# A change to a kernel

A Trainium2 kernel in raw Bass. Each change is traced through the code before it is run; then its result is given, and at the end why.

## The inputs

From the reference program:

~~~python
kernel_name = 'mk_xattn_seq_d1_seqx_r2_80a393'
~~~

The reference program's inputs, by name, type and shape:

~~~text
x: float32 [16, 512, 512]
ctx_1024: float32 [16, 512, 512]
L0_xattn_Wq: float32 [512, 512]
L0_xattn_bq: float32 [512]
L0_xattn_Wk: float32 [512, 512]
L0_xattn_bk: float32 [512]
L0_xattn_Wv: float32 [512, 512]
L0_xattn_bv: float32 [512]
L0_xattn_Wo: float32 [512, 512]
L0_xattn_bo: float32 [512]
L0_xattn_ln1_g: float32 [512]
L0_xattn_ln1_b: float32 [512]
L0_xattn_W1: float32 [512, 2048]
L0_xattn_b1: float32 [2048]
L0_xattn_W2: float32 [2048, 512]
L0_xattn_b2: float32 [512]
L0_xattn_ln2_g: float32 [512]
L0_xattn_ln2_b: float32 [512]
~~~

## The kernel

This version passes the check below. Parts that the changes do not touch are left out, as marked.

~~~python
import numpy as np
import concourse.bass as bass
from concourse import mybir
from contextlib import ExitStack
F32 = mybir.dt.float32
F32R = mybir.dt.float32r
BF16 = mybir.dt.bfloat16
U32 = mybir.dt.uint32
U16 = mybir.dt.uint16
F16 = mybir.dt.float16
ALU = mybir.AluOpType
ACT = mybir.ActivationFunctionType
AX_X = mybir.AxisListType.X
P = 128
HEADS = 16
MASKED = -1e30
LN_EPS = 1e-5
PROB_BITS = 10
NORM_BOUND = 24.0
VALUE_TOP = 16.0
HEAD_TOP = 2.0
ONES = 49152.0
EXPONENT = 0x7F800000
HALF_TOP = 16384.0
SUM_TOP = 8192.0
BACK = 2
class Item:
    def __init__(self, n):
        self.n, self.parity = n, n % 2
def due(window, slot, slots, items, first, span=1):
    for back in range(BACK + 1):
        k = slot + slots * back - first
        if 0 <= k < span and 0 <= window - back < items:
            yield Item(window - back), k
def after_first(steps):
    return [(item, k) for item, k in steps if item.n]
def wait_for(eng, sem, per, item, c):
    if per * item.n + c > 0:
        eng.wait_ge(sem, per * item.n + c)
def side_by_side(first, second, start, pace):
    at = 0
    for _ in first:
        at += 1
        if at > start and (at - start) % pace == 0:
            next(second)
    for _ in second:
        pass
class Bounds:
    def __init__(self, nc, stack, w1, w2, b1, g1, be1):
        def sb(name, shape, dt=F32):
            return stack.enter_context(nc.sbuf_tensor(name, shape, dt))
        def sem(name):
            return stack.enter_context(nc.semaphore(name))
        self.w1, self.w2 = (w.rearrange("r (c n) -> (r c) n", n=512) for w in (w1, w2))
        self.pairs = w2.shape[0] // (2 * P)
        self.mixed_w2 = nc.dram_tensor("mixed_w2", [P, self.pairs, 7, 256], F32, kind="Internal").ap()
# ... lines 57 to 70 left out
        self.rows = nc.dram_tensor("scan_rows", [P, 4], F32, kind="Internal").ap()
# ... lines 72 to 83 left out
    def tiles(self, step):
        w, k = (self.w2, step) if step < self.pairs else (self.w1, step - self.pairs)
        return [w[(2 * k + n) * P:(2 * k + n + 1) * P, :] for n in (1, 0)]
    def column(self, step):
        return 1 if step < self.pairs else 0
def attention(nc, stack, xT, cT, weights, biases, ctx_rows, stored, load_first, load_second, bounds):
    B, D, S = xT.shape
    KT = D // P
    GROUPS = HEADS // 4
    HD = D // HEADS
    QT = S // P
    VW = 2 * HD + 2
    SLOTS = 12 * GROUPS
    SCALE = float(HD) ** -0.5
    PROB_BIAS = PROB_BITS * float(np.log(2.0))
    assert D == S == 512 and HD == 32 and B % 2 == 0 and B > BACK
    LOAD = {"c": (0, 1, 2, 3), "x": (2, 5, 8, 11)}
    LOOK = {"c": (8, 10), "x": (15, 19)}
    TOPS = 20
    SPREAD = 21
    GATHER = 25
    RANGE = 30
    SPLIT = {"c": 35, "x": 47}
    SPLIT_STEP = 3
    LIN = 47
    OUT = LIN + 4
    MAX_AT = LIN + 25
    ROW_AT = MAX_AT + 11
    ST_AT = ROW_AT + 6
    PV_AT = ST_AT + 4
    UNITS = [("v", 0), ("v", 1), ("k", 0), ("q", 0), ("v", 2), ("k", 1), ("q", 1), ("v", 3),
             ("k", 2), ("q", 2), ("k", 3), ("q", 3)]
    KQ_INDEX = {u: n for n, u in enumerate(u for u in UNITS if u[0] != "v")}
    GROUP_READY = {t: OUT + 4 * UNITS.index(("q", t)) + 1 for t in range(GROUPS)}
    V_READY = UNITS.index(("v", QT - 1)) + 1
    FIRST_LOADS = LIN + 4 * UNITS.index(("v", QT - 1)) + 5 - SLOTS
    SECOND_LOADS = FIRST_LOADS + 14
    SCAN_LOAD = 16
    SCAN_LOOK = SLOTS + 2
    MIX = SLOTS - 2
    MIX_STORE = SLOTS + 11
    SCANS = 2
    SCALE_STEPS = range(SCAN_LOOK - SLOTS + 12, SCAN_LOOK - SLOTS + 22, 2)
    MAX_UNITS = [(0, (0, 1, 2, 3)), (1, (0, 1)), (1, (2, 3)), (2, (0,)), (2, (1,)), (2, (2,)), (2, (3,)),
                 (3, (0,)), (3, (1,)), (3, (2,)), (3, (3,))]
    NMAX = len(MAX_UNITS)
    ST_UNITS = [((0, 0),), ((1, 0), (3, 3 * P)), ((2, 0),)]
    ST_WIDTH = [4 * P, 4 * P, 2 * P]
    KINDS = ("c", "x")
    WEIGHTS = ("v", "k", "q")
    FIRST_TURN = [(w, j) for j in range(KT) for w in "vc"]
    FIRST_SPLITS = {LIN + 1: "k", LIN + 5: "q"}
    FIRST_X_SPLIT = LIN + 6
    FIRST_STEPS = 16
    RANGE_STEPS = 7
    RANGE_VALUE = 5
    SHARED_MOVES = {(0, 0): range(1, 12, 2), (0, 1): range(1, 12, 2), (B - 1, 2): range(2, 12, 3),
                    (B - 1, 3): range(2, 12, 3)}
    NCHUNK = 2 * KT
    CONSTS = 5 + 3 + 3 + 2
    PROBS = 4
    def sem(name):
        return stack.enter_context(nc.semaphore(name))
    with ExitStack() as place:
        first = place.enter_context(nc.sbuf_tensor("first", [P, len(WEIGHTS), KT, D], F32))
        first_rows_in = place.enter_context(nc.sbuf_tensor("first_rows_in", [P, 2, P, 4], F32))
    with ExitStack() as held:
        def sb(name, shape, dt):
            return held.enter_context(nc.sbuf_tensor(name, shape, dt))
        sb("feed_own", [P, 16384 + 12288 + 12288 + 8192 + 8192 + 2048], mybir.dt.uint8)
        acts = sb("acts", [P, 2, 2, 2, KT, S], F16)
        raw = {"c": sb("raw_c", [P, KT, S], F32), "x": sb("raw_x", [P, KT, S], F32)}
        W = {w: sb(f"w{w}", [P, 2, KT, D], F16) for w in WEIGHTS}
        stage = sb("stage", [P, 2, 2, 2, S], F16)
        scan = sb("scan", [P, KT, D], F32)
        heads_at = sb("heads", [P, GROUPS, 2, 4, S], F16)
        heads = [heads_at[:, (t + 2) % GROUPS, :, :, :] for t in range(GROUPS)]
        probs = sb("probs", [P, PROBS, S], F32)
        prob_hi = sb("prob_hi", [P, 4, S], F16)
        prob_lo = sb("prob_lo", [P, 4, S], F16)
        V = sb("V", [P, 2, QT, HEADS, VW], F16)
        maxima = sb("maxima", [P, 2, QT, 4], F32)
        negmax_parts = sb("negmax_parts", [P, 2, 4, QT], F16)
        rows = sb("rows", [P, 2, 32], F16)
        osum = sb("osum", [P, QT, HD], F32)
        onorm = sb("onorm", [P, 2, QT, 4, HD], F32)
        bias = sb("bias", [P, 2, GROUPS], F32)
        identb = sb("identb", [P, P], BF16)
        mask_q = sb("mask_q", [P, S], BF16)
        mask_q0 = sb("mask_q0", [P, P], BF16)
        mask_k = sb("mask_k", [P, 2, P], BF16)
        mask_k0 = sb("mask_k0", [P, 1, P], BF16)
        first_part = sb("first_part", [P, 2, 4, 2], F32)
        first_top = sb("first_top", [P, 2, 4], F32)
        first_range = sb("first_range", [P, 2, 4], F32)
        bias_part = sb("bias_part", [P, 2], F32)
        weight_top = sb("weight_top", [P, 2, 2], F32)
        weight_power = sb("weight_power", [P, 2, 2], F32)
        weight_least = sb("weight_least", [P, 2], F32)
        weight_scale = sb("weight_scale", [P, 2, 2], F32)
        weight_units = sb("weight_units", [P, 2], F32)
# ... lines 185 to 196 left out
        lin_ps = held.enter_context(nc.psum_tensor("lin_ps", [P, 2, 512], F32))
        max_ps = held.enter_context(nc.psum_tensor("max_ps", [P, 2, 512], F32))
        st_ps = held.enter_context(nc.psum_tensor("st_ps", [P, 2, 512], F32))
        o_ps = held.enter_context(nc.psum_tensor("o_ps", [P, 2, 512], F32))
        misc_end = sb("misc_end", [P, 32], mybir.dt.uint8)
    first_out = nc.dram_tensor("first_out", [2, P, 4], F32, kind="Internal").ap()
    top_rows = nc.dram_tensor("top_rows", [P, 2], F32, kind="Internal").ap()
# ... lines 204 to 227 left out
    max_done = sem("max_done")
    max_passed = sem("max_passed")
    max_read = sem("max_read")
    neg_step = sem("neg_step")
    rows_ready = sem("rows_ready")
    rows_loaded = [sem(f"rows_loaded{i}") for i in range(2)]
    st_done = sem("st_done")
    exp_done = sem("exp_done")
    ph_done = sem("ph_done")
    pl_done = sem("pl_done")
    pv_done = sem("pv_done")
    o_step = sem("o_step")
    o_out = sem("o_out")
    def chunk_of(kind, j):
        return KINDS.index(kind) * KT + j
    def act_part(item, kind, part):
        return acts[:, item.parity, KINDS.index(kind), part, :, :]
    def ranged(item, step):
        if item.n == 0:
            return first_step, 2 * FIRST_STEPS
        return range_step, RANGE_STEPS * (item.n - 1) + step
    def shared(item, t):
        return SHARED_MOVES.get((item.n, t), ())
    def heads_moves(t):
        for part in range(3):
            for i in range(4):
                four = stage[32 * i:32 * i + 32, t % 2, :, :, :].rearrange("p a b n -> p (a b) n")
                pick = (four[:, 0:3:2, :], four[:, 1:3, :], four[:, 0:4:3, :])[part]
                yield heads[t][32 * part:32 * part + 32, :, i, :], pick
    def sync(sp):
        def load(kind, item, j):
            src = {"c": cT, "x": xT}[kind][item.n, j * P:(j + 1) * P, :]
            sp.dma_start(raw[kind][:, j, :], src).then_inc(raw_loaded[kind][j], 16)
        def load_weight(w, j):
            sp.dma_start(first[:, WEIGHTS.index(w), j, :], weights[w][j * P:(j + 1) * P, :]
                         ).then_inc(first_loaded[w][j], 16)
        start = Item(0)
        for j in range(KT):
            load_weight("v", j)
            load("c", start, j)
        for i, w in enumerate("kq"):
            sp.dma_start(bias[:, i, :], biases[w]).then_inc(const_loaded, 16)
        for j in range(KT):
# ... lines 271 to 286 left out
        for window in range(B + BACK):
# ... lines 288 to 354 left out
    def gpsimd(pool):
# ... lines 356 to 360 left out
        pool.wait_ge(consts, 3)
        pool.memset(V[:, :, :, :, 2 * HD:VW], 1.0).then_inc(consts, 1)
        pool.wait_ge(consts, 4)
        pool.affine_select(out=identb[:, :], in_=zeros, compare_op=ALU.not_equal, fill=1.0,
                           base=0, pattern=[[-1, P]], channel_multiplier=1).then_inc(consts, 1)
        pool.memset(mask_q[:, 0:S - P], 0.0).then_inc(consts, 1)
        pool.affine_select(out=mask_q[:, S - P:S], in_=zeros, compare_op=ALU.is_gt, fill=MASKED,
                           base=0, pattern=[[-1, P]], channel_multiplier=1).then_inc(consts, 1)
        pool.affine_select(out=mask_q0[:, :], in_=zeros, compare_op=ALU.is_gt, fill=MASKED,
                           base=0, pattern=[[-1, P]], channel_multiplier=1).then_inc(consts, 1)
        for tile, n in ((mask_k, 2), (mask_k0, 1)):
            for i in range(n):
                pool.affine_select(out=tile[:, i, :], in_=zeros, compare_op=ALU.is_gt, fill=MASKED,
                                   base=0, pattern=[[1, P]], channel_multiplier=-1).then_inc(consts, 1)
        pool.wait_ge(consts, CONSTS - 2)
        pool.memset(mask_q0[0:1, 0:1], 0.0).then_inc(consts, 1)
        pool.memset(mask_k0[0:1, :, 0:1], 0.0).then_inc(consts, 1)
        for window in range(B + BACK):
            for s in range(SLOTS):
                for item, k in due(window, s, SLOTS, B, ST_AT, SLOTS):
                    w = ST_WIDTH[k % 3]
                    wait_for(pool, ph_done, SLOTS, item, k + 1)
                    wait_for(pool, pv_done, SLOTS, item, k + 1 - 4)
                    pool.tensor_tensor(prob_lo[:, k % 4, 0:w], probs[:, k % PROBS, 0:w],
                                       prob_hi[:, k % 4, 0:w], ALU.subtract).then_inc(pl_done, 1)
                for n, (out, in0, op, in1) in enumerate(((4, 0, ALU.add, 1), (5, 2, ALU.add, 3), (6, 1, ALU.add, 2),
                                                         (0, 0, ALU.subtract, 2), (3, 3, ALU.subtract, 1))):
                    for item, _ in due(window, s, SLOTS, B, MIX + 3 * n):
                        if item.n >= bounds.pairs:
                            continue
                        block = scan[:, :, :].rearrange("p i (h n) -> p (i h) n", n=256)
                        if n == 0:
                            for i in range(SCANS):
                                wait_for(pool, bounds.loaded[i], 16, item, 16)
                        if n == 3:
                            wait_for(pool, bounds.seen, 1, item, 1)
                        if n >= 3:
                            wait_for(pool, bounds.mixed, 5, item, 3)
                        pool.tensor_tensor(block[:, out, :], block[:, in0, :], block[:, in1, :], op
                                           ).then_inc(bounds.mixed, 1)
                yield
    def scalar(act):
        def split(item, kind, j):
            wait_for(act, raw_loaded[kind][j], 16, item, 16)
            act.wait_ge(*ranged(item, 3))
            act.activation(act_part(item, kind, 0)[:, j, :], raw[kind][:, j, :], ACT.Copy,
                           scale=inverse[:, item.n % 3, KINDS.index(kind):KINDS.index(kind) + 1]).then_inc(hi_done, 1)
        def split_weight(w, j):
            i, column = (1, 0) if w == "q" else (0, "kv".index(w))
            act.wait_ge(first_loaded[w][j], 16)
            act.wait_ge(first_step, FIRST_STEPS * i + 10)
            act.activation(W[w][:, 0, j, :], first[:, WEIGHTS.index(w), j, :], ACT.Copy,
                           scale=weight_scale[:, i, column:column + 1]).then_inc(w_hi, 1)
        def split_first_c(j):
            act.wait_ge(raw_loaded["c"][j], 16)
            act.wait_ge(first_step, FIRST_STEPS)
            act.activation(acts[:, 0, 0, 0, j, :], raw["c"][:, j, :], ACT.Copy, scale=inverse[:, 0, 0:1]
                           ).then_inc(hi_done, 1)
        for w, j in FIRST_TURN:
# ... lines 420 to 423 left out
        for window in range(B + BACK):
            for s in range(SLOTS):
# ... lines 426 to 431 left out
                for n, (kind, t) in enumerate(UNITS):
                    for item, _ in due(window, s, SLOTS, B, OUT + 4 * n):
                        wait_for(act, lin_step, SLOTS, item, 4 * n + 4)
                        if kind == "v":
                            wait_for(act, pv_done, SLOTS, item, 1 - SLOTS)
                            act.activation(V[:, item.parity, t, :, HD:2 * HD],
                                           lin_ps[:, n % 2, :].rearrange("p (h d) -> p h d", d=HD), ACT.Copy
                                           ).then_inc(v_hi, 1)
                            continue
                        i = "kq".index(kind)
                        wait_for(act, heads_loaded[(t - 2) % GROUPS], 192, item, 192 if t > 1 else 0)
                        act.wait_ge(*ranged(item, 7))
                        act.activation(stage[:, t % 2, 1 - i, 0, :], lin_ps[:, n % 2, :],
                                       ACT.Identity, bias=act_bias[:, item.n % 3, i, t:t + 1]).then_inc(kq_hi, 1)
                for t in range(GROUPS):
                    for item, _ in due(window, s, SLOTS, B, GROUP_READY[t]):
                        if shared(item, t):
                            wait_for(act, lin_out, len(UNITS), item, UNITS.index(("q", t)) + 1)
                            wait_for(act, st_done, SLOTS, item, 12 * t + 12 - SLOTS)
                        for n, (dst, src) in enumerate(heads_moves(t)):
                            if n in shared(item, t):
                                act.dma_start(dst, src).then_inc(heads_loaded[t], 16)
                for kind in KINDS:
                    for j in range(KT):
                        for item, _ in after_first(due(window, s, SLOTS, B, SPLIT[kind] + SPLIT_STEP * j)):
                            wait_for(act, lin_step, SLOTS, item, -SLOTS)
                            split(item, kind, j)
                for item, k in due(window, s, SLOTS, B, ST_AT + 1, SLOTS):
                    w = ST_WIDTH[k % 3]
                    wait_for(act, exp_done, SLOTS, item, k + 1)
                    wait_for(act, pv_done, SLOTS, item, k + 1 - 4)
                    act.activation(prob_hi[:, k % 4, 0:w], probs[:, k % PROBS, 0:w], ACT.Copy).then_inc(ph_done, 1)
                for item, k in due(window, s, SLOTS, B, ST_AT, SLOTS):
                    w = ST_WIDTH[k % 3]
                    wait_for(act, st_done, SLOTS, item, k + 1)
                    wait_for(act, pl_done, SLOTS, item, k + 1 - PROBS)
                    at = item.n % 3
                    act.activation(probs[:, k % PROBS, 0:w], st_ps[:, k % 2, 0:w], ACT.Exp, bias=PROB_BIAS,
                                   scale=exp_scale[:, at:at + 1]).then_inc(exp_done, 1)
                yield
    def vector(dve):
        def split(item, kind, j):
            i = KINDS.index(kind)
            wait_for(dve, hi_done, NCHUNK, item, chunk_of(kind, j) + 1)
            dve.scalar_tensor_tensor(out=act_part(item, kind, 1)[:, j, :], in0=raw[kind][:, j, :],
                                     scalar=inverse[:, item.n % 3, i:i + 1], in1=act_part(item, kind, 0)[:, j, :],
                                     op0=ALU.mult, op1=ALU.subtract).then_inc(lo_done, 1)
        def split_weight(w, j):
            i, column = (1, 0) if w == "q" else (0, "kv".index(w))
            dve.wait_ge(w_hi, WEIGHTS.index(w) * KT + j + 1)
            dve.scalar_tensor_tensor(out=W[w][:, 1, j, :], in0=first[:, WEIGHTS.index(w), j, :],
                                     scalar=weight_scale[:, i, column:column + 1], in1=W[w][:, 0, j, :],
                                     op0=ALU.mult, op1=ALU.subtract).then_inc(w_lo, 1)
        def first_look(i, column, half, loaded, tile):
            for one in loaded:
                dve.wait_ge(one, 16)
            dve.tensor_reduce(first_part[:, i, column, half:half + 1],
                              tile[:, 2 * half:2 * half + 2, :].rearrange("p i n -> p (i n)"), AX_X, ALU.max,
                              apply_absolute_value=True).then_inc(first_seen[i], 1)
        def first_bias(i):
            dve.wait_ge(const_loaded, 32)
            dve.tensor_reduce(first_part[:, i, 2, 0:1], bias[:, i, :], AX_X, ALU.max,
                              apply_absolute_value=True).then_inc(first_seen[i], 1)
        def first_join(i, looks):
            dve.wait_ge(first_seen[i], looks)
            dve.tensor_reduce(first_top[:, i, :], first_part[:, i, :, :], AX_X, ALU.max).then_inc(first_step, 1)
# ... lines 498 to 626 left out
        for window in range(B + BACK):
            for s in range(SLOTS):
# ... lines 629 to 655 left out
                for h in range(HEADS):
                    t, i = h // 4, h % 4
                    o = o_ps[:, h % 2, 0:QT * VW].rearrange("p (q w) -> p q w", w=VW)
                    for item, _ in due(window, s, SLOTS, B, PV_AT + 3 * h + 3):
                        wait_for(dve, pv_done, SLOTS, item, 3 * h + 3)
                        wait_for(dve, o_out, HEADS, item, h)
                        dve.tensor_reduce(osum[:, :, :],
                                          o[:, :, 0:2 * HD].rearrange("p q (c d) -> p q d c", c=2),
                                          AX_X, ALU.add).then_inc(o_step, 1)
                        dve.reciprocal(o[:, :, 2 * HD], o[:, :, 2 * HD]).then_inc(o_step, 1)
                    for item, _ in due(window, s, SLOTS, B, PV_AT + 3 * h + 4):
                        wait_for(dve, o_step, 2 * HEADS, item, 2 * h + 2)
# ... lines 668 to 671 left out
                        dve.tensor_tensor(onorm[:, t % 2, :, i, :], osum[:, :, :],
                                          o[:, :, 2 * HD].unsqueeze(2).to_broadcast([P, QT, HD]), ALU.mult
                                          ).then_inc(o_out, 1)
                for t in range(GROUPS):
                    for item, _ in due(window, s, SLOTS, B, ROW_AT + 12 * t):
# ... lines 677 to 682 left out
                        dve.scalar_tensor_tensor(out=lo, in0=by_head, scalar=-1.0 / ONES, in1=hi,
                                                 op0=ALU.mult, op1=ALU.subtract).then_inc(neg_step, 1)
                        wait_for(dve, neg_step, 2 * GROUPS, item, 2 * t + 2)
                        wait_for(dve, rows_loaded[t % 2], 128, item, 64 * (t // 2))
# ... lines 687 to 709 left out
                for n, (kind, t) in enumerate(UNITS):
                    for item, _ in due(window, s, SLOTS, B, OUT + 4 * n):
                        if kind == "v":
                            wait_for(dve, v_hi, QT, item, t + 1)
                            dve.tensor_tensor(V[:, item.parity, t, :, 0:HD],
                                              lin_ps[:, n % 2, :].rearrange("p (h d) -> p h d", d=HD),
                                              V[:, item.parity, t, :, HD:2 * HD], ALU.subtract
                                              ).then_inc(lin_out, 1)
                            continue
# ... lines 719 to 722 left out
                        dve.scalar_tensor_tensor(out=stage[:, t % 2, 1 - i, 1, :], in0=lin_ps[:, n % 2, :],
                                                 scalar=act_bias[:, item.n % 3, i, t:t + 1],
                                                 in1=stage[:, t % 2, 1 - i, 0, :],
                                                 op0=ALU.add, op1=ALU.subtract).then_inc(lin_out, 1)
                for t in range(GROUPS):
                    for item, k in due(window, s, SLOTS, B, MAX_AT + 12 * t, 12):
                        if k < NMAX:
# ... lines 730 to 742 left out
                            for a, h in enumerate(hs):
                                last = dve.tensor_tensor_reduce(
                                    out=scores[:, a, :], in0=scores[:, a, :], in1=mask_q[:, S - w:S], scale=1.0,
                                    scalar=MASKED, op0=ALU.add, op1=ALU.max, accum_out=maxima[:, t % 2, q, h:h + 1])
                            last.then_inc(max_read, 1)
                if window == B and s in SCALE_STEPS:
                    next(scale_steps)
                yield
    def tensor(pe):
        def scores_for_max(item, t, k):
# ... lines 753 to 761 left out
            for a, i in enumerate(hs):
                last = pe.matmul(max_ps[:, bank, a * w:(a + 1) * w], heads[t][0:96, 0, i, q * P:(q + 1) * P],
                                 heads[t][0:96, 1, i, 0:w], start=(a == 0), stop=(q > 0 and a == len(hs) - 1),
                                 skip_group_check=True)
            if q == 0:
                last = pe.matmul(max_ps[:, bank, :].rearrange("p (h n) -> p h n", n=P), identb[:, :],
                                 mask_q0[:, :].unsqueeze(1).to_broadcast([P, 4, P]), start=False, stop=True,
                                 skip_group_check=True)
            last.then_inc(max_done, 1)
        def linear(window, s):
            for n, (kind, t) in enumerate(UNITS):
                for item, j in due(window, s, SLOTS, B, LIN + 4 * n, 4):
# ... lines 774 to 781 left out
                    for m, (aw, aa) in enumerate(((0, 0), (0, 1), (1, 0))):
                        if kind == "v":
                            last = pe.matmul(lin_ps[:, n % 2, :], act_part(item, side, aw)[:, j, t * P:(t + 1) * P],
                                             W[kind][:, aa, j, :], start=(j == 0 and m == 0),
                                             stop=(j == KT - 1 and m == 2))
                        else:
                            last = pe.matmul(lin_ps[:, n % 2, :], W[kind][:, aw, j, t * P:(t + 1) * P],
                                             act_part(item, side, aa)[:, j, :], start=(j == 0 and m == 0),
                                             stop=(j == KT - 1 and m == 2))
                    last.then_inc(lin_step, 1)
        def maximum_scores(window, s):
            for t in range(GROUPS):
                for item, k in due(window, s, SLOTS, B, MAX_AT + 12 * t, 12):
                    if k < NMAX:
                        scores_for_max(item, t, k)
        def transposed_scores(window, s):
            for item, k in due(window, s, SLOTS, B, ST_AT, SLOTS):
                t, i, c = k // 12, k // 3 % 4, k % 3
                if k % 12 == 0:
                    wait_for(pe, rows_loaded[t % 2], 128, item, 64 * (t // 2 + 1))
                wait_for(pe, exp_done, SLOTS, item, k + 1 - 2)
                for m, (kt, at) in enumerate(ST_UNITS[c]):
                    w = S - kt * P
                    pe.matmul(st_ps[:, k % 2, at:at + w], heads[t][0:98, 1, i, kt * P:(kt + 1) * P],
                              heads[t][0:98, 0, i, kt * P:S], start=(m == 0), stop=False,
                              skip_group_check=True)
        def values(window, s):
            for item, k in due(window, s, SLOTS, B, PV_AT, SLOTS):
                h, c = k // 3, k % 3
                if k == 0:
                    wait_for(pe, lin_out, len(UNITS), item, V_READY)
                if c == 0:
                    wait_for(pe, o_out, HEADS, item, h - 1)
                wait_for(pe, pl_done, SLOTS, item, k + 1)
                for m, (kt, at) in enumerate(ST_UNITS[c]):
                    for q in range(kt, QT):
                        col = at + (q - kt) * P
                        o = o_ps[:, h % 2, q * VW:(q + 1) * VW]
                        v = V[:, item.parity, kt, h, :]
                        pe.matmul(o[:, 0:2 * HD + 1], prob_hi[:, k % 4, col:col + P], v[:, 0:2 * HD + 1],
                                  start=(k % 3 == 0 and q == 0), stop=False, skip_group_check=True)
                        last = pe.matmul(o[:, HD:2 * HD + 1], prob_lo[:, k % 4, col:col + P],
                                         v[:, HD:2 * HD + 1], start=False, stop=(c == 2),
                                         skip_group_check=True)
                last.then_inc(pv_done, 1)
        def masks(window, s):
            for item, k in due(window, s, SLOTS, B, ST_AT, SLOTS):
                unit = ST_UNITS[k % 3]
                tiles = st_ps[:, k % 2, :].rearrange("p (c n) -> p c n", n=P)[:, 0:KT:unit[-1][1] // P or KT, :]
                last = pe.matmul(tiles, identb[:, :], mask_k[:, 0:len(unit), :] if k % 3 else mask_k0[:, :, :],
                                 start=False, stop=True, skip_group_check=True)
                last.then_inc(st_done, 1)
        for window in range(B + BACK):
            for s in range(SLOTS):
                linear(window, s)
                maximum_scores(window, s)
                transposed_scores(window, s)
                masks(window, s)
                values(window, s)
                yield
    programs = Programs(sync, gpsimd, scalar, vector, tensor)
    programs.full_slots = SLOTS * B
    programs.sequences = B
# ... lines 845 to 849 left out
    programs.outputs_staged = [(heads_loaded[t], 192 * B) for t in (2, 3)]
    programs.v_read = (pv_done, SLOTS * (B - 1))
    programs.heads_read = [(st_done, SLOTS * (B - 1) + 12 * (t + 1)) for t in range(GROUPS)]
    programs.probs_read = (pv_done, SLOTS * B)
    programs.lin_read = (lin_out, len(UNITS) * B)
    programs.max_read = (max_read, NMAX * GROUPS * B)
    programs.st_read = (exp_done, SLOTS * B)
    programs.o_read = (o_out, HEADS * B)
    return programs
class Programs:
    def __init__(self, sync, gpsimd, scalar, vector, tensor):
        self.sync, self.gpsimd, self.scalar, self.vector, self.tensor = sync, gpsimd, scalar, vector, tensor
FIRST_VECTORS = ("bo",)
FRONT_VECTORS = ("g1", "be1")
BACK_VECTORS = ("b2", "g2", "be2")
class Early:
    def __init__(self, nc, stack, d):
        self.FIRST, self.RAW, self.U = 4, 6, 2
        with ExitStack() as place:
            def sb(name, shape, dt=F32):
                return place.enter_context(nc.sbuf_tensor(name, shape, dt))
# ... lines 871 to 875 left out
        self.stored = [stack.enter_context(nc.semaphore(f"stored{i}")) for i in range(2)]
        self.raw_loaded = [stack.enter_context(nc.semaphore(f"w_loaded{i}")) for i in range(self.RAW)]
        self.o_loaded = [stack.enter_context(nc.semaphore(f"o_loaded{u}")) for u in range(self.U)]
        self.x_loaded = stack.enter_context(nc.semaphore("x_loaded"))
        self.columns_loaded = stack.enter_context(nc.semaphore("columns_loaded"))
        self.first_loaded = stack.enter_context(nc.semaphore("bo_loaded"))
        self.front_loaded = stack.enter_context(nc.semaphore("front_loaded"))
        self.back_loaded = stack.enter_context(nc.semaphore("back_loaded"))
    def load_blocks(self, sp, u, rows, loaded):
        for b in range(P // 32):
            src = rows.rearrange("(a t) (j b f) -> b t j a f", t=32, f=32, b=P // 32)[b]
            dst = self.o_in[32 * b:32 * b + 32, u, :].rearrange("t (j a f) -> t j a f", f=32, a=P // 32)
            sp.dma_start(dst, src).then_inc(loaded[u], 16)
    def load_tokens(self, sp, ctx_rows, x):
        for u in range(self.U):
            self.load_blocks(sp, u, ctx_rows[u * P:(u + 1) * P, :], self.o_loaded)
        sp.dma_start(self.x_in[:, :, :], x.rearrange("(u p) n -> p u n", p=P)).then_inc(self.x_loaded, 16)
    def load_first(self, sp, ctx_rows, wo):
        for n in range(self.FIRST):
            sp.dma_start(self.raw[:, n, :], wo[n * P:(n + 1) * P, :]).then_inc(self.raw_loaded[n], 16)
        self.load_blocks(sp, 0, ctx_rows[0:P, :], self.o_loaded)
    def load_second(self, sp, ctx_rows, columns):
        self.load_blocks(sp, 1, ctx_rows[P:2 * P, :], self.o_loaded)
        for tile, src in columns:
            sp.dma_start(tile[:, :], src).then_inc(self.columns_loaded, 16)
    def load_vectors(self, sp, vectors, names, loaded):
        for v in names:
            src = vectors[v].rearrange("(a n) -> a n", a=1)
            sp.dma_start(self.vec[v][:, :], src.to_broadcast([P, src.shape[1]])).then_inc(loaded, 16)
    def load_x(self, sp, x):
        src = x[0:self.U * P, :].rearrange("(u p) n -> p u n", p=P)
        sp.dma_start(self.x_in[:, :, :], src).then_inc(self.x_loaded, 16)
def feed(nc, stack, vectors, ctx_rows, x, wo, w1, w2, b1c, bvc, early, out, bounds, before):
    N, D = x.shape
    FF = w1.shape[1]
    KT, FT = D // P, FF // P
    U = early.U
    T = U * P
    CHUNKS = N // T
    SLOTS = FT
    assert early.FIRST == KT
    assert D == 512 and FT == 16 and N % T == 0 and CHUNKS % 2 == 0 and CHUNKS > BACK
    LOAD = 0
    FRONT_LOADS = 1
    BACK_LOADS = 7
    FILL = {0: 5, 1: 5, 2: 5, 3: 5, 8: 5, 9: 5, 10: 5, 11: 5, 12: 5, 13: 5, 14: 5, 15: 5}
    ADD_BO = 2
    OTR = 2
    PROJ = 5
    RES = 6
# ... lines 926 to 932 left out
    STORE = RES2 + 9
    W1Q = FF // 512
    RAW = early.RAW
    PAIRS = FT // 2
    PRODUCTS = 7
    HALVES = ((0, 1, 2, 3), (4, 5, 6))
    HS = 4
    HF = 3
    def sem(name):
        return stack.enter_context(nc.semaphore(name))
# ... lines 943 to 945 left out
    x1_rows = nc.dram_tensor("x1_rows", [T, D], F32, kind="Internal").ap()
    with ExitStack() as held:
        def sb(name, shape, dt=F32):
            return held.enter_context(nc.sbuf_tensor(name, shape, dt))
        def skip(name, nbytes):
            sb(name, [P, nbytes], mybir.dt.uint8)
        Wo = sb("Wo", [P, 2, KT, D], F32R)
        skip("at_early", 12288 + 12288 + 4096 + 4096)
        x1_halves = sb("x1_halves", [P, 2, 2, KT, T], F16)
        block_turned = sb("block_turned", [P, KT, P])
        W1 = sb("W1", [P, 2, KT, FF], F16)
        turned = sb("turned", [P, 2, 2, KT, T], F32R)
        W2 = sb("W2", [P, PAIRS, 2, PRODUCTS, 256], F16)
        bo_row0 = sb("bo_row0", [P, D])
        hf = sb("hf", [P, HF, PRODUCTS + 2, P])
        skip("over_heads", 16384 - 2048 - 13824)
        hs = sb("hs", [P, HS, 2, PRODUCTS, P], F16)
        skip("over_probs", 16384 - 14336)
        x1 = sb("x1", [P, 2, U, D])
# ... lines 965 to 974 left out
        front = held.enter_context(nc.psum_tensor("front", [P, 2, 512], F32))
        h_ps = held.enter_context(nc.psum_tensor("h_ps", [P, 2, 512], F32))
        acc = held.enter_context(nc.psum_tensor("acc", [P, 4, 512], F32))
# ... lines 978 to 1022 left out
    def w1_chunks(f):
        return KT + order.index(("w1", 4 * (f // (FT // W1Q)) + KT - 1)) + 1
    def w2_chunks(p):
        return KT + order.index(("w2", (PRODUCTS * (p + 1) - 1) // 2)) + 1
    def over_w2(n):
        last = 2 * n + 1
        end = 7168 * (last // PRODUCTS) + 512 * (PRODUCTS + last % PRODUCTS + 1)
        parts = ((24576, before.outputs_staged[0]), (24576, before.outputs_staged[1]),
                 (40960, before.heads_read[2]), (49152, before.heads_read[3]))
        return [done for at, done in parts if end > at]
    def split_slot(n):
        return PROJ + (n - KT) * 2 // 3
    def raw_slot(n):
        return raw[:, n % RAW, :]
    def part_of(n, part):
        if n >= KT and order[n - KT][0] == "w2":
            return chunks[n][1][part]
        return chunks[n][1][:, part, :]
    def raw_of(n):
        if n >= KT and order[n - KT][0] == "w2":
            return raw_slot(n).rearrange("p (h n) -> p h n", h=2)
        return raw_slot(n)
    def weights_due(window, slot, behind=0):
        if window <= BACK:
            return [n for n in range(KT, len(chunks)) if split_slot(n) + behind == slot + SLOTS * window]
        return []
    def norm_items(window, slot, steady, first):
        rest = after_first(due(window, slot, SLOTS, CHUNKS, NORM1 + steady))
        return [item for item, _ in (*rest, *due(window, slot, SLOTS, 1, NORM1 + first))]
    def turn_items(window, slot, kind, at):
        rest = after_first(due(window, slot, SLOTS, CHUNKS, at))
        return [item for item, _ in (*rest, *due(window, slot, SLOTS, 1, at + kind))]
    LNS = 2 * U + 4
# ... lines 1056 to 1059 left out
    BV_AT = PROJ - 1
    bv_parts = turned[:, 1, :, :, 0:P]
    def sync(sp):
        def token_rows(a, item):
            return a[item.n * T:(item.n + 1) * T, :]
        for _ in range(KT):
            yield
        for window in range(CHUNKS + BACK):
# ... lines 1068 to 1105 left out
    def gpsimd(pool):
        for _ in range(KT):
            yield
        for window in range(CHUNKS + BACK):
            for s in range(SLOTS):
# ... lines 1111 to 1127 left out
                for item, k in due(window, s, SLOTS, CHUNKS, FFN1 + 2, FT):
                    if k % 2 == 0:
# ... lines 1130 to 1132 left out
                        pool.tensor_tensor(h[:, 3:5, :], h[:, 2:9:6, :], h[:, 0:2, :], ALU.add).then_inc(h_mixed, 1)
                        pool.tensor_tensor(h[:, 5:7, :], h[:, 0:9:8, :], h[:, 1:3, :], ALU.subtract
                                           ).then_inc(h_mixed, 1)
                        pool.tensor_tensor(h[:, 7, :], h[:, 1, :], h[:, 2, :], ALU.add).then_inc(h_mixed, 1)
                yield
    def scalar(act):
        for n in range(KT):
            act.wait_ge(raw_loaded[n], 16)
            act.activation(part_of(n, 0), raw_slot(n), ACT.Copy).then_inc(w_hi, 1)
            yield
        def root(norm, item):
            wait_for(act, ln_var[norm], 1, item, 1)
            act.activation(sd[:, norm, :], ve[:, norm, :], ACT.Sqrt).then_inc(ln_sd[norm], 1)
        for window in range(CHUNKS + BACK):
            for s in range(SLOTS):
                for kind, at in ((0, OTR), (1, X1_TURN)):
                    for u in range(U):
                        for item in turn_items(window, s, kind, at + (1 + 2 * u, u)[kind]):
                            n = U * kind + u
                            both = turned[:, item.parity, :, :, u * P:(u + 1) * P]
                            if kind:
                                wait_for(act, x1_turned, U, item, u + 1)
                                wait_for(act, h_done, FT, item, -FT)
                                act.activation(x1_halves[:, item.parity, 0, :, u * P:(u + 1) * P],
                                               block_turned[:, :, :], ACT.Copy, scale=scale_x1
                                               ).then_inc(turned_hi, 1)
                                continue
                            else:
# ... lines 1161 to 1164 left out
                                if item.n == 1:
                                    act.wait_ge(bv_done, 1)
                            act.activation(both[:, 0, :, :], block_turned[:, :, :], ACT.Copy).then_inc(turned_hi, 1)
                if (window, s) == (0, OTR + 1):
                    act.wait_ge(early.columns_loaded, 32)
                    act.activation(bv_parts[:, 0, :, :], bvc[:, :].unsqueeze(2).to_broadcast([P, KT, P]), ACT.Copy
                                   ).then_inc(bv_hi, 1)
                for n in weights_due(window, s):
# ... lines 1173 to 1176 left out
                    if n >= KT and order[n - KT][0] == "w2":
                        for done in over_w2(order[n - KT][1]):
                            act.wait_ge(*done)
                    act.activation(part_of(n, 0), raw_of(n), ACT.Copy, scale=weight_scale[n]).then_inc(w_hi, 1)
                for item, _ in due(window, s, SLOTS, CHUNKS, NORM1):
                    root(0, item)
                for item, _ in due(window, s, SLOTS, CHUNKS, NORM2):
                    root(1, item)
                for item, k in due(window, s, SLOTS, CHUNKS, FFN1 + 3, FT):
                    if k % 2 == 0:
# ... lines 1187 to 1190 left out
                        wait_for(act, ffn_done, FT, item, 2 * (p + 1 - HS))
                        act.activation(hs[:, p % HS, 0, :, :], hf[:, (PAIRS * item.n + p) % HF, 1:1 + PRODUCTS, :], ACT.Copy
                                       ).then_inc(h_hi, 1)
                for item, f in due(window, s, SLOTS, CHUNKS, FFN1, FT):
# ... lines 1195 to 1205 left out
    def vector(dve):
        for n in range(KT):
            dve.wait_ge(w_hi, n + 1)
            dve.tensor_tensor(part_of(n, 1), raw_slot(n), part_of(n, 0), ALU.subtract).then_inc(w_lo, 1)
            yield
        def statistics(norm, item, u, tile):
            dve.bn_stats(stats[:, norm, u, :], tile).then_inc(ln_step[norm], 1)
        def variance(norm, item):
            wait_for(dve, ln_step[norm], LNS, item, U)
            dve.tensor_copy(gate[:, norm, :], stats[:, norm, 0, 0:1]).then_inc(ln_step[norm], 1)
            for u in range(U):
                dve.bn_aggr(mv[:, norm, u, :], stats[:, norm, u, :]).then_inc(ln_step[norm], 1)
            wait_for(dve, ln_step[norm], LNS, item, 2 * U + 1)
            dve.tensor_scalar(ve[:, norm, :], mv[:, norm, :, 1], LN_EPS, None, ALU.add).then_inc(ln_var[norm], 1)
        def centre(norm, item, tiles):
            for u, tile in enumerate(tiles):
                dve.scalar_tensor_tensor(out=tile, in0=tile, scalar=mv[:, norm, u, 0:1],
                                         in1=vec[f"g{norm + 1}"][:, :], op0=ALU.subtract, op1=ALU.mult
                                         ).then_inc(ln_scaled[norm], 1)
        def roots(norm, item):
# ... lines 1226 to 1237 left out
        def normalise(norm, item, tiles, first=0):
            for u, tile in enumerate(tiles, first):
                wait_for(dve, ln_scaled[norm], U, item, u + 1)
                dve.scalar_tensor_tensor(out=tile, in0=tile, scalar=rs[:, norm, 2, u:u + 1],
                                         in1=vec[f"be{norm + 1}"][:, :], op0=ALU.mult, op1=ALU.add
                                         ).then_inc(ln_out[norm], 1)
        for window in range(CHUNKS + BACK):
            for s in range(SLOTS):
# ... lines 1246 to 1268 left out
                for kind, at in ((0, OTR), (1, X1_TURN)):
                    for u in range(U):
                        for item in turn_items(window, s, kind, at + (1 + 2 * u, u)[kind]):
                            n = U * kind + u
                            wait_for(dve, turned_hi, 2 * U, item, n + 1)
                            if kind:
                                both = x1_halves[:, item.parity, :, :, u * P:(u + 1) * P]
                                dve.scalar_tensor_tensor(out=both[:, 1, :, :], in0=block_turned[:, :, :],
                                                         scalar=scale_x1, in1=both[:, 0, :, :], op0=ALU.mult,
                                                         op1=ALU.subtract).then_inc(turned_lo, 1)
                                continue
                            both = turned[:, item.parity, :, :, u * P:(u + 1) * P]
                            dve.tensor_tensor(both[:, 1, :, :], block_turned[:, :, :], both[:, 0, :, :], ALU.subtract
                                              ).then_inc(turned_lo, 1)
                if (window, s) == (0, OTR + 1):
                    dve.wait_ge(bv_hi, 1)
                    dve.tensor_tensor(bv_parts[:, 1, :, :], bvc[:, :].unsqueeze(2).to_broadcast([P, KT, P]),
                                      bv_parts[:, 0, :, :], ALU.subtract).then_inc(bv_lo, 1)
                for u in range(U):
                    for item, _ in due(window, s, SLOTS, CHUNKS, RES + u):
# ... lines 1289 to 1350 left out
                for item, k in due(window, s, SLOTS, CHUNKS, FFN1 + 4, FT):
                    if k % 2 == 0:
                        p = k // 2
                        wait_for(dve, h_hi, PAIRS, item, p + 1)
                        dve.tensor_tensor(hs[:, p % HS, 1, :, :], hf[:, (PAIRS * item.n + p) % HF, 1:1 + PRODUCTS, :],
                                          hs[:, p % HS, 0, :, :], ALU.subtract).then_inc(h_lo, 1)
                for n in weights_due(window, s):
                    dve.wait_ge(w_hi, n + 1)
# ... lines 1359 to 1362 left out
    def tensor(pe):
        for _ in range(KT):
            yield
        for window in range(CHUNKS + BACK):
            for s in range(SLOTS):
                if (window, s) == (0, BV_AT):
# ... lines 1369 to 1371 left out
                    for j in range(KT):
                        for m, (aa, aw) in enumerate(((0, 0), (0, 1), (1, 0))):
                            last = pe.matmul(front[:, 1, :], bv_parts[:, aa, j, :], Wo[:, aw, j, :],
                                             start=(j == 0 and m == 0), stop=(j == KT - 1 and m == 2))
                    last.then_inc(bv_done, 1)
                for u in range(U):
                    for item, _ in due(window, s, SLOTS, CHUNKS, PROJ + u):
# ... lines 1379 to 1384 left out
                        for j in range(KT):
                            for m, (aa, aw) in enumerate(((0, 0), (0, 1), (1, 0))):
                                last = pe.matmul(front[:, u, :], turned[:, item.parity, aa, j, u * P:(u + 1) * P],
                                                 Wo[:, aw, j, :], start=(j == 0 and m == 0),
                                                 stop=(j == KT - 1 and m == 2))
                        last.then_inc(proj_done, 1)
                for item, f in due(window, s, SLOTS, CHUNKS, FFN1, FT):
                    if f == 0:
# ... lines 1393 to 1398 left out
                    for j in range(KT):
                        for m, (aw, aa) in enumerate(((0, 0), (0, 1), (1, 0))):
                            last = pe.matmul(h_ps[:, f % 2, 0:T], W1[:, aw, j, f * P:(f + 1) * P],
                                             x1_halves[:, item.parity, aa, j, :], start=(j == 0 and m == 0),
                                             stop=(j == KT - 1 and m == 2))
                    last.then_inc(h_done, 1)
                for item, k in due(window, s, SLOTS, CHUNKS, FFN2, FT):
                    p, half = k // 2, k % 2
# ... lines 1407 to 1414 left out
                    for n in HALVES[half]:
                        for m, (aa, aw) in enumerate(((0, 0), (0, 1), (1, 0))):
                            last = pe.matmul(acc_products[:, n, :], hs[:, p % HS, aa, n, :], W2[:, p, aw, n, :],
                                             start=(p == 0 and m == 0 and n % 2 == 0),
                                             stop=(p == PAIRS - 1 and m == 2), skip_group_check=True)
                    last.then_inc(ffn_done, 1)
                if window == 0 and s in FILL:
                    if s == 0:
# ... lines 1423 to 1430 left out
INPUTS = ["xT", "cT", "x", "Wq", "Wk", "Wv", "Wo", "W1", "W2", "bq", "bk", "bv", "b1",
          "bo", "g1", "be1", "b2", "g2", "be2"]
FEED_AFTER = 45
FEED_PACE = 2
def build(nc, a, out):
    tokens, d = a["x"].shape
    ctx_rows = nc.dram_tensor("ctx_rows", [tokens, d], F32, kind="Internal").ap()
    vectors = {v: a[v] for v in FIRST_VECTORS + FRONT_VECTORS + BACK_VECTORS}
    with ExitStack() as stack:
        bounds = Bounds(nc, stack, a["W1"], a["W2"], a["b1"], a["g1"], a["be1"])
        b1c = stack.enter_context(nc.sbuf_tensor("b1c", list(a["b1"].shape), F32))
        bvc = stack.enter_context(nc.sbuf_tensor("bvc", list(a["bv"].shape), F32))
# ... lines 1443 to 1450 left out
        def _(sp):
            side_by_side(one.sync(sp), two.sync(sp), one.full_slots + FEED_AFTER, FEED_PACE)
        @block.gpsimd
        def _(pool):
            side_by_side(one.gpsimd(pool), two.gpsimd(pool), one.full_slots + FEED_AFTER, FEED_PACE)
        @block.scalar
        def _(act):
            side_by_side(one.scalar(act), two.scalar(act), one.full_slots + FEED_AFTER, FEED_PACE)
        @block.vector
        def _(dve):
            side_by_side(one.vector(dve), two.vector(dve), one.full_slots + FEED_AFTER, FEED_PACE)
        @block.tensor
        def _(pe):
            side_by_side(one.tensor(pe), two.tensor(pe), one.full_slots + FEED_AFTER, FEED_PACE)
def kernel(**inputs):
    import concourse.bacc as bacc
    from concourse.bass_utils import run_bass_kernel_spmd
    def given(name):
        return np.asarray(inputs[name])
    def columns(v):
        return v.reshape(-1, P).T
# ... lines 1472 to 1481 left out
    for name in INPUTS:
        arrays["in_" + name] = np.ascontiguousarray(layout[name])
        args[name] = nc.dram_tensor("in_" + name, arrays["in_" + name].shape, F32, kind="ExternalInput").ap()
    out = nc.dram_tensor("out", [b * s, d], F32, kind="ExternalOutput").ap()
# ... lines 1486 to 1489 left out
~~~

## The check

Each version is built for the chip and then run in the instruction-level simulator with its race detector on. The run must end, and the outputs must be finite and agree with the reference within bounds. A version can fail by a data race, a semaphore race, a deadlock, NaN or inf, wrong values, a read of memory that it has not written, or a refusal by the build. The simulator fills memory that was never written with NaN and refuses most reads of bytes that still belong to an earlier tile. The race detector takes semaphore waits and drains, with what follows from them, as order. Queue order serves between TensorE's matmuls and transposes, except in the row-tile case below; on another engine it does not order a compute instruction's write after an earlier compute instruction's read, whatever the distance. It also counts as data races, when nothing orders them, two engines on one PSUM bank and 32-partition quadrant, reads included; two matmuls from different row tiles of one tiling mode into one bank and quadrant; and two Pool instructions in which different Q7 cores both read or both write the same 16 partitions, the cores being counted from each operand's start partition. A wait on an engine's compute instruction covers its earlier compute instructions. Most reads of SBUF or PSUM bytes last written under another tensor's name are refused, padding included.

## Change 1, to the kernel above

~~~diff
--- before.py
+++ after.py
@@ -141,7 +141,7 @@
                     (B - 1, 3): range(2, 12, 3)}
     NCHUNK = 2 * KT
     CONSTS = 5 + 3 + 3 + 2
-    PROBS = 4
+    PROBS, PARTS = 3, 5
     def sem(name):
         return stack.enter_context(nc.semaphore(name))
     with ExitStack() as place:
@@ -159,8 +159,8 @@
         heads_at = sb("heads", [P, GROUPS, 2, 4, S], F16)
         heads = [heads_at[:, (t + 2) % GROUPS, :, :, :] for t in range(GROUPS)]
         probs = sb("probs", [P, PROBS, S], F32)
-        prob_hi = sb("prob_hi", [P, 4, S], F16)
-        prob_lo = sb("prob_lo", [P, 4, S], F16)
+        prob_hi = sb("prob_hi", [P, PARTS, S], F16)
+        prob_lo = sb("prob_lo", [P, PARTS, S], F16)
         V = sb("V", [P, 2, QT, HEADS, VW], F16)
         maxima = sb("maxima", [P, 2, QT, 4], F32)
         negmax_parts = sb("negmax_parts", [P, 2, 4, QT], F16)
@@ -380,9 +380,9 @@
                 for item, k in due(window, s, SLOTS, B, ST_AT, SLOTS):
                     w = ST_WIDTH[k % 3]
                     wait_for(pool, ph_done, SLOTS, item, k + 1)
-                    wait_for(pool, pv_done, SLOTS, item, k + 1 - 4)
-                    pool.tensor_tensor(prob_lo[:, k % 4, 0:w], probs[:, k % PROBS, 0:w],
-                                       prob_hi[:, k % 4, 0:w], ALU.subtract).then_inc(pl_done, 1)
+                    wait_for(pool, pv_done, SLOTS, item, k + 1 - PARTS)
+                    pool.tensor_tensor(prob_lo[:, k % PARTS, 0:w], probs[:, k % PROBS, 0:w],
+                                       prob_hi[:, k % PARTS, 0:w], ALU.subtract).then_inc(pl_done, 1)
                 for n, (out, in0, op, in1) in enumerate(((4, 0, ALU.add, 1), (5, 2, ALU.add, 3), (6, 1, ALU.add, 2),
                                                          (0, 0, ALU.subtract, 2), (3, 3, ALU.subtract, 1))):
                     for item, _ in due(window, s, SLOTS, B, MIX + 3 * n):
@@ -456,11 +456,6 @@
                         for item, _ in after_first(due(window, s, SLOTS, B, SPLIT[kind] + SPLIT_STEP * j)):
                             wait_for(act, lin_step, SLOTS, item, -SLOTS)
                             split(item, kind, j)
-                for item, k in due(window, s, SLOTS, B, ST_AT + 1, SLOTS):
-                    w = ST_WIDTH[k % 3]
-                    wait_for(act, exp_done, SLOTS, item, k + 1)
-                    wait_for(act, pv_done, SLOTS, item, k + 1 - 4)
-                    act.activation(prob_hi[:, k % 4, 0:w], probs[:, k % PROBS, 0:w], ACT.Copy).then_inc(ph_done, 1)
                 for item, k in due(window, s, SLOTS, B, ST_AT, SLOTS):
                     w = ST_WIDTH[k % 3]
                     wait_for(act, st_done, SLOTS, item, k + 1)
@@ -468,6 +463,11 @@
                     at = item.n % 3
                     act.activation(probs[:, k % PROBS, 0:w], st_ps[:, k % 2, 0:w], ACT.Exp, bias=PROB_BIAS,
                                    scale=exp_scale[:, at:at + 1]).then_inc(exp_done, 1)
+                for item, k in due(window, s, SLOTS, B, ST_AT + 1, SLOTS):
+                    w = ST_WIDTH[k % 3]
+                    wait_for(act, exp_done, SLOTS, item, k + 1)
+                    wait_for(act, pv_done, SLOTS, item, k + 1 - PARTS)
+                    act.activation(prob_hi[:, k % PARTS, 0:w], probs[:, k % PROBS, 0:w], ACT.Copy).then_inc(ph_done, 1)
                 yield
     def vector(dve):
         def split(item, kind, j):
@@ -818,9 +818,9 @@
                         col = at + (q - kt) * P
                         o = o_ps[:, h % 2, q * VW:(q + 1) * VW]
                         v = V[:, item.parity, kt, h, :]
-                        pe.matmul(o[:, 0:2 * HD + 1], prob_hi[:, k % 4, col:col + P], v[:, 0:2 * HD + 1],
+                        pe.matmul(o[:, 0:2 * HD + 1], prob_hi[:, k % PARTS, col:col + P], v[:, 0:2 * HD + 1],
                                   start=(k % 3 == 0 and q == 0), stop=False, skip_group_check=True)
-                        last = pe.matmul(o[:, HD:2 * HD + 1], prob_lo[:, k % 4, col:col + P],
+                        last = pe.matmul(o[:, HD:2 * HD + 1], prob_lo[:, k % PARTS, col:col + P],
                                          v[:, HD:2 * HD + 1], start=False, stop=(c == 2),
                                          skip_group_check=True)
                 last.then_inc(pv_done, 1)
~~~

### Trace

1. The diff, hunk by hunk.
 - Constants: `PROBS = 4` becomes `PROBS, PARTS = 3, 5`.
 - SBUF: `probs` loses one 512-column F32 slot; `prob_hi` and `prob_lo` go from 4 to 5 slots of 512 F16 columns.
 - Pool: the `prob_lo` subtract indexes the parts by `k % PARTS` and waits `pv_done` at `k + 1 - PARTS`.
 - ACT: the `prob_hi` copy moves behind the Exp within a slot, with its `ph_done` increment, index `k % PARTS` and wait `k + 1 - PARTS`.
 - PE: both `values` matmuls read `k % PARTS`.

2. Space. Old bytes per partition: probs 4·512·4 = 8192, prob_hi 4·512·2 = 4096, prob_lo 4096, in all 16384. New: 3·2048 = 6144, 5·1024 = 5120, 5120, in all 16384. Tensors declared after `prob_lo` keep their addresses. The second phase covers the same range with `hs` (14336) and `skip("over_probs", 16384 - 14336)`, so that sum still matches. `programs.probs_read = (pv_done, SLOTS * B)` names the last value matmul, behind every Exp, hi and lo. No fault of space or layout.

3. Operand legality. Dtypes, partitions and engines stay as they were; Pool still touches only SBUF (`prob_lo`, `probs`, `prob_hi`), ACT reads `st_ps` and writes SBUF. Column slices `0:w` with w 512 or 256 stay inside a slot. Every slot that PE reads at k is written at the same k by ACT and Pool first: `wait_for(pe, pl_done, SLOTS, item, k + 1)`, and pl_done follows ph_done. Nothing unwritten is read.

4. Can ACT's new order deadlock? Let g = 48·n + k be the running count. In the slot at ST_AT + g + 1, ACT now issues Exp g+1, then hi g. Exp g+1 waits st_done g+2 and pl_done (g+1)+1−3 = g−1, that is lo g−2, which needs hi g−2, issued two slots earlier. PE's scores g+1 wait exp_done g, met by Exp g−1. Before masks g+1, PE has to finish values g−4, needing pl_done g−3. None of these needs hi g. First trips: Exp 0, 1 and 2 have no positive pl_done threshold; Exp 3 waits pl_done 1, from lo 0, from hi 0, which ACT issued in slot ST_AT+1. Middle trip g = 20: Exp 21 waits pl_done 19, lo 18, hi 18 in slot ST_AT+19. Last trip: hi 47 of the last item comes without a later Exp. No cycle.

5. Three slots of `probs`. Exp g overwrites slot g % 3 last read by hi g−3 and lo g−3. Its wait pl_done ≥ g−2 means lo g−3 is complete, and lo waited `ph_done`, so hi g−3 is complete too. Across items: 48 % 3 = 0, so slot k % 3 equals g % 3. Item 1, k = 0: slot 0, last user k = 45 of item 0, wait pl_done 48+1−3 = 46 covers lo 45. This is closed by `k + 1 - PROBS`.

6. Five slots of the parts inside item 0. k = 5 uses slot 0, read before by values 0; hi waits pv_done 5+1−5 = 1. k = 20: slot 0, last used by k = 15, wait 16. k = 47: slot 2, last used by 42, wait 43. All exact.

7. Five slots across the item boundary. SLOTS = 12·GROUPS = 48, and 48 % 5 = 3, whereas 48 % 4 was 0. The index is `k % PARTS` with k restarting at 0, so the rotation jumps. The last items of item 0: k = 43 uses slot 3, 44 slot 4, 45 slot 0, 46 slot 1, 47 slot 2. Item 1 k = 0 writes slot 0, last read by values 45. Required: pv_done ≥ 46. Given: 48·1 + 0 + 1 − 5 = 44, which covers values 43 only. Item 1 k = 1: slot 1, required 47, given 45. k = 2: slot 2, required 48, given 46. From k = 3 the waits suffice: slot 3 was last read by values 43 (44 needed, 47 given).

8. Does another chain order hi 48 (item 1, k = 0) after values 45? ST_AT = 47+25+11+6 = 89, PV_AT = 93. hi 48 is in slot 89+1+48 = 138; values 45 is in slot 93+45 = 138 on PE. Behind the moved Exp, ACT has also passed st_done 50 for Exp 49. PE's slot runs `transposed_scores`, `masks`, `values`, so that mask is issued before values 45; a wait on it covers values 44 at most. exp_done 49 is ACT's own. pl_done 49+1−2 for Exp 49 is 48, which is Pool's lo 47, not PE's read. So values 45 stays uncovered.

9. Other waits in ACT's program. The V evacuation of item 2 waits `pv_done` at 96+1−48 = 49, but first at slot 51+96 = 147, behind slot 138. lin_step waits up to slot 138 concern linear groups, which stand before `values` in each PE slot. The unshared head moves are not on ACT; the shared ones wait lin_out, and only those of the last item also st_done. Some ACT lines at the slot's head are left out; nothing printed makes them wait for a value matmul of that same slot, and B ≥ 4 makes item 1 certain.

10. The lo write on Pool. lo 48 waits ph_done 49 and pv_done 44, the same short bound, and writes `prob_lo` slot 0 that values 45 reads. ACT's write of `prob_hi` and PE's read are on different engines, and the Trainium skill (the architecture page) says that engines synchronise only through semaphores. So both writes are unordered against PE reads.

11. Forecast. Space, operands, `probs` rotation and liveness close. The fault met first is hi 48 overwriting `prob_hi` slot 0 while values 45 may still read it: the wait is two counts short because 5 does not divide 48. The missing order holds on every schedule; wrong values would only be its possible consequence. A data race is expected.

Verdict before the run: it fails with a data race (chance of passing: 4 in 100).

### Result

The version failed with a data race.

~~~text
RaceCondition: Single-core race (core 0)
WRITE(prob_hi) without proper synchronization with prior op READ(prob_hi) which is PE instruction #792, but this WRITE is only synchronized with PE instructions through #791.
Prior Instruction I-25743 :  PE Matmult wait:S[pl_done]>=46 out=[dt.float32@o_ps_set+512:[[1024, 128], [1, 65]]] in=[dt.float16@V_set+990:[[8448, 128], [1, 65]], dt.float16@prob_hi_set:[[2560, 128], [1, 128]]] start_tensor_calc=True stop_tensor_calc=False tile_size=(128, 128) tile_position=(0, 0) 
Current Instruction I-7156 : ACT Activation wait:S[pv_done]>=44 out=[dt.float16@prob_hi_set:[[2560, 128], [1, 512]]] in=[dt.float32@probs_set:[[1536, 128], [1, 512]], 0, 1, 0] func=ActivationFunctionType.Copy  update:S[ph_done]++1
~~~

## Trying a fix

Step 7 found this. The PE Matmult with `pl_done` >= 46 is values 45 of item 0, reading `prob_hi` slot 0; the ACT copy with `pv_done` >= 44 is item 1's k = 0. Rotating all three engines' parts by `SLOTS * item.n + k` makes the waits exact.

~~~diff
--- before.py
+++ after.py
@@ -382,6 +382,7 @@
                     wait_for(pool, ph_done, SLOTS, item, k + 1)
                     wait_for(pool, pv_done, SLOTS, item, k + 1 - PARTS)
-                    pool.tensor_tensor(prob_lo[:, k % PARTS, 0:w], probs[:, k % PROBS, 0:w],
-                                       prob_hi[:, k % PARTS, 0:w], ALU.subtract).then_inc(pl_done, 1)
+                    part = (SLOTS * item.n + k) % PARTS
+                    pool.tensor_tensor(prob_lo[:, part, 0:w], probs[:, k % PROBS, 0:w],
+                                       prob_hi[:, part, 0:w], ALU.subtract).then_inc(pl_done, 1)
                 for n, (out, in0, op, in1) in enumerate(((4, 0, ALU.add, 1), (5, 2, ALU.add, 3), (6, 1, ALU.add, 2),
                                                          (0, 0, ALU.subtract, 2), (3, 3, ALU.subtract, 1))):
@@ -468,5 +469,6 @@
                     wait_for(act, exp_done, SLOTS, item, k + 1)
                     wait_for(act, pv_done, SLOTS, item, k + 1 - PARTS)
-                    act.activation(prob_hi[:, k % PARTS, 0:w], probs[:, k % PROBS, 0:w], ACT.Copy).then_inc(ph_done, 1)
+                    part = (SLOTS * item.n + k) % PARTS
+                    act.activation(prob_hi[:, part, 0:w], probs[:, k % PROBS, 0:w], ACT.Copy).then_inc(ph_done, 1)
                 yield
     def vector(dve):
@@ -809,4 +811,5 @@
             for item, k in due(window, s, SLOTS, B, PV_AT, SLOTS):
                 h, c = k // 3, k % 3
+                part = (SLOTS * item.n + k) % PARTS
                 if k == 0:
                     wait_for(pe, lin_out, len(UNITS), item, V_READY)
@@ -819,7 +822,7 @@
                         o = o_ps[:, h % 2, q * VW:(q + 1) * VW]
                         v = V[:, item.parity, kt, h, :]
-                        pe.matmul(o[:, 0:2 * HD + 1], prob_hi[:, k % PARTS, col:col + P], v[:, 0:2 * HD + 1],
+                        pe.matmul(o[:, 0:2 * HD + 1], prob_hi[:, part, col:col + P], v[:, 0:2 * HD + 1],
                                   start=(k % 3 == 0 and q == 0), stop=False, skip_group_check=True)
-                        last = pe.matmul(o[:, HD:2 * HD + 1], prob_lo[:, k % PARTS, col:col + P],
+                        last = pe.matmul(o[:, HD:2 * HD + 1], prob_lo[:, part, col:col + P],
                                          v[:, HD:2 * HD + 1], start=False, stop=(c == 2),
                                          skip_group_check=True)
~~~

With running count g = 48·n + k, hi g and lo g write slot g % 5, last read by values g − 5; their `pv_done` wait of g − 4 covers it. At g = 48 the slot is 3, read by values 43, and 44 suffices. Counts, waits and space stay unchanged, and `probs` still divides 48 by 3. The remaining risk is a left-out line that uses the old slots, or a later fault that this race hid. Chance of passing: 91 in 100.

The patched version passed the check.

The run confirms that the patched version passes the check, though it was not run on a chip. The patch cures the fault: parts rotate by the running count in `prob_hi` and `prob_lo` alike, with no wait added. It gives up no part of the change; three `probs` slots, five part slots and the moved copy stay. The hunks were not tested alone. The printed uses of both tensors are mended.

## Why change 1 failed

By itself, a reuse wait that counts back a fixed number of units protects a slot only if it reaches that slot's last reader; a slot index that follows the same count ensures this. This rule is the code's arithmetic. Before the change `k % 4` and `k + 1 - 4` agreed across items, as 48 % 4 = 0. The architecture page adds that engines synchronise only through semaphores, so a chip could overwrite the operand before the matmul reads it.

The trace in hindsight. Step 7 decided it, and step 8 looked for another chain. One number in step 8 is false: "pl_done 49+1−2 for Exp 49 is 48, which is Pool's lo 47". The line uses `k + 1 - PROBS` with PROBS = 3, so the wait is 47, Pool's lo 46; step 4 had the formula right. The conclusion stands, since lo 46 itself waits for `pv_done` at only 46 + 1 − 5 = 42. Step 9 rested partly on left-out ACT lines; the message settles it, as no wait reached the read. Step 10's second fault, the `prob_lo` write with the same short bound, is likely but not named by the run; the patched version indexes it by `part` and lacks it.

To carry over. When a buffer's slot count is changed and its index restarts for each item, check that the units per item divide by the new count; if not, compare the reuse wait at the first units of the next item with the last reader of that very slot.
